# DLRM interaction and top MLP with one-hot lookups for some tables

A Trainium2 kernel in raw Bass, and a series of changes to it. Each change is traced through the code, then its result is given.

The kernel handles 512 batch rows per block as four 128-row tiles, gathering most fields by indirect DMA into `rows` and looking the `PICKED` tables up with one-hot matmuls one block ahead. The tensor engine transposes the gathered fields into `ps_t[0]` and `ps_t[1]`, the vector engine moves even groups and the scalar engine odd groups into `xt`, and gram matmuls through `ps_g` then fill `feat`. `feat`, the dense input and the first weights are split into high and low parts for the first layer, and two more layers follow. Nothing is scheduled automatically: each engine runs its own stream, and counting semaphores such as `t_ready`, `t_free`, `l_ready`, `l_free` and `g_free` order every shared buffer. The first weights are staged in `w1_raw`, which lies in the part of `rows` that tiles 2 and 3 use later.

## The inputs

The reference program's inputs, by name, type and shape:

~~~text
r_dense_features: float32 [2048, 128]
ids: int32 [2048, 26]
tbl_0: float32 [1250, 128]
tbl_1: float32 [125000, 128]
tbl_2: float32 [1000, 128]
tbl_3: float32 [1000, 128]
tbl_4: float32 [12500, 128]
tbl_5: float32 [1000, 128]
tbl_6: float32 [12500, 128]
tbl_7: float32 [1000, 128]
tbl_8: float32 [1250, 128]
tbl_9: float32 [1000, 128]
tbl_10: float32 [1250, 128]
tbl_11: float32 [1250, 128]
tbl_12: float32 [1250, 128]
tbl_13: float32 [1000, 128]
tbl_14: float32 [1250, 128]
tbl_15: float32 [1250, 128]
tbl_16: float32 [1250, 128]
tbl_17: float32 [1000, 128]
tbl_18: float32 [1000, 128]
tbl_19: float32 [1000, 128]
tbl_20: float32 [12500, 128]
tbl_21: float32 [1000, 128]
tbl_22: float32 [1000, 128]
tbl_23: float32 [1250, 128]
tbl_24: float32 [1250, 128]
tbl_25: float32 [12500, 128]
W_top1: float32 [607, 512]
b_top1: float32 [512]
W_top2: float32 [512, 256]
b_top2: float32 [256]
W_top3: float32 [256, 1]
~~~

## The kernel

This version passes the check below.

~~~python
from contextlib import ExitStack
import concourse.bass as bass
from concourse import mybir
P = 128
Q = 32
F32 = mybir.dt.float32
F32R = mybir.dt.float32r
I32 = mybir.dt.int32
ACT = mybir.ActivationFunctionType
ALU = mybir.AluOpType
PICKED = (2, 3, 17, 18)
def runs(fields):
    out = []
    for at, f in enumerate(fields):
        if out and out[-1][1] + out[-1][2] == f:
            out[-1][2] += 1
        else:
            out.append([at, f, 1])
    return out
def part(n, places, i):
    return range(n * i // places, n * (i + 1) // places)
def dlrm_tower(nc, dense, ids, ids_t, tables, w_top1, b_top1, w_top2, b_top2, w_top3, out):
    B, D = dense.shape
    F = len(tables)
    NF = F + 1
    H1, H2 = w_top1.shape[1], w_top2.shape[1]
    U = 4
    BS = U * P
    BLOCKS = B // BS
    NG = 4
    NCOL = 28
    CH = NCOL // 4
    UG = 8
    UNITS = P // (NG * UG)
    N1, N2 = H1 // P, H2 // P
    turned = [f for f in range(NF) if f not in PICKED]
    TG = 4
    TGROUPS = -(-len(turned) // TG)
    NT = TGROUPS * U // 2
    NP = len(PICKED)
    V = tables[PICKED[0]].shape[0]
    VC = 8
    VP = V // VC
    RING = 4
    LOOKS = NP * VC
    TILE_LOOKS = 3
    TILE_PLACES = 2 + UNITS
    LAYER_LOOKS = LOOKS - U * TILE_LOOKS
    L1_PLACES = 3
    LAYER_PLACES = 1 + N1 * L1_PLACES + 1 + N1 + 1
    assert all(tables[f].shape[0] == V for f in PICKED) and V == VC * VP and VP <= P and VC % RING == 0
    assert D == P and F < NCOL <= Q and B == BLOCKS * BS and TGROUPS * U % 2 == 0 and BLOCKS > 1
    with ExitStack() as ctx:
        def sb(name, shape, dt=F32):
            return ctx.enter_context(nc.sbuf_tensor(name, shape, dt))
        def psum(name, shape):
            return ctx.enter_context(nc.psum_tensor(name, shape, F32))
        def sem(name):
            return ctx.enter_context(nc.semaphore(name))
        ident = sb("ident", [P, P])
        ids_sb = sb("ids_sb", [P, B // P, F], I32)
        ids_now = sb("ids_now", [P, U, F], I32)
        rows = sb("rows", [P, U, len(turned), D])
        xt = sb("xt", [P, P, Q])
        looked = sb("looked", [P, 2, NP, BS])
        raw = sb("raw", [VP, 2, VC, D])
        tbl_hi = sb("tbl_hi", [VP, 2, VC, D], F32R)
        tbl_lo = sb("tbl_lo", [VP, 2, VC, D], F32R)
        ids_row = sb("ids_row", [P, 2, BS], I32)
        onehot = sb("onehot", [VP, RING, BS], F32R)
        row_no = sb("row_no", [P, VC])
        feat = sb("feat", [P, CH, P])
        feat_hi = sb("feat_hi", [P, CH, BS], F32R)
        feat_lo = sb("feat_lo", [P, CH, BS], F32R)
        x_hi = sb("x_hi", [P, BS], F32R)
        x_lo = sb("x_lo", [P, BS], F32R)
        w1_hi = sb("w1_hi", [P, CH, H1], F32R)
        w1_lo = sb("w1_lo", [P, CH, H1], F32R)
        w1x_hi = sb("w1x_hi", [P, H1], F32R)
        w1x_lo = sb("w1x_lo", [P, H1], F32R)
        w2 = sb("w2", [P, N1, H2])
        w3 = sb("w3", [P, N2])
        b1 = sb("b1", [P, N1])
        b2 = sb("b2", [P, N2])
        h1 = sb("h1", [P, N1, BS])
        h2 = sb("h2", [P, N2, BS])
        y = sb("y", [1, BS])
        late = U - 2
        assert 2 * len(turned) * D >= (CH + 2) * H1
        w1_raw = rows[:, late:U].rearrange("p u f d -> p (u f d)")[:, 0:(CH + 2) * H1]\
            .rearrange("p (c n) -> p c n", n=H1)
        ps_t = [psum(f"ps_t{i}", [P, TG * P]) for i in range(2)]
        ps_g = [psum(f"ps_g{i}", [P, UG, P]) for i in range(2)]
        ps_m, ps_l = psum("ps_m", [P, BS]), psum("ps_l", [P, BS])
        ident_zero, ident_ready = sem("ident_zero"), sem("ident_ready")
        row_no_ready = sem("row_no_ready")
        pads_ready = sem("pads_ready")
        w1_zero, w1_loaded, wx_loaded = sem("w1_zero"), sem("w1_loaded"), sem("wx_loaded")
        wx_summed, w1_hi_ready, w1_lo_ready = sem("wx_summed"), sem("w1_hi_ready"), sem("w1_lo_ready")
        wr_loaded = sem("wr_loaded")
        ids_loaded, ids_copied = sem("ids_loaded"), sem("ids_copied")
        tiles_begun = sem("tiles_begun")
        dense_loaded = [sem(f"dense_loaded{u}") for u in range(U)]
        gathered = [sem(f"gathered{u}") for u in range(U)]
        slot_free = sem("slot_free")
        raw_loaded = [sem(f"raw_loaded{i}") for i in range(2)]
        hi_ready, lo_ready = sem("hi_ready"), sem("lo_ready")
        onehot_ready = sem("onehot_ready")
        onehot_begun = sem("onehot_begun")
        l_ready, l_free = sem("l_ready"), sem("l_free")
        m_ready, m_free = sem("m_ready"), sem("m_free")
        filled = sem("filled")
        t_ready = [sem(f"t_ready{i}") for i in range(2)]
        t_free = [sem(f"t_free{i}") for i in range(2)]
        g_ready = sem("g_ready")
        g_free = [sem(f"g_free{i}") for i in range(2)]
        f_hi_ready, f_lo_ready = sem("f_hi_ready"), sem("f_lo_ready")
        y_stored = sem("y_stored")
        block = ctx.enter_context(nc.Block())
        def pair_row(a, b):
            return D + F + a * (F - 1) - a * (a - 1) // 2 + b - a - 1
        def before(k):
            return 2 if k >= 2 else k + NP - max(x for x in range(NP) if x % 2 == k % 2)
        def turns_done(i, s, u):
            return NT * s + len(range(i, TGROUPS * (u + 1), 2)) + 1
        def tile_looks(u, i):
            return [u * TILE_LOOKS + x for x in part(TILE_LOOKS, TILE_PLACES, i)]
        def layer_looks(i):
            return [U * TILE_LOOKS + x for x in part(LAYER_LOOKS, LAYER_PLACES, i)]
        @block.gpsimd
        def _(pool):
            pool.wait_ge(ident_zero, 1)
            nc.gpsimd.affine_select(out=ident[:, :], in_=ident[:, :], compare_op=ALU.not_equal, fill=1.0,
                                    base=0, pattern=[[-1, P]], channel_multiplier=1).then_inc(ident_ready, 1)
            nc.gpsimd.iota(row_no[:, :], pattern=[[1, VC]], base=0, channel_multiplier=VC,
                           allow_small_or_imprecise_dtypes=True).then_inc(row_no_ready, 1)
            pool.wait_ge(ids_loaded, 16)
            with pool.Fori(0, BLOCKS) as s:
                for u in range(U):
                    pool.wait_ge(slot_free, U * s + u + 1)
                    nc.gpsimd.tensor_copy(ids_now[:, u, :], ids_sb[:, U * s + u, :]).then_inc(ids_copied, 1)
                    pool.wait_ge(ids_copied, U * s + u + 1)
                    pool.sem_inc(tiles_begun, 1)
                    for at, f in enumerate(turned[:-1]):
                        pool.indirect_dma_start(
                            rows[:, u, at, :], None, tables[f],
                            bass.IndirectOffsetOnAxis(ids_now[:, u, f:f + 1], 0)).then_inc(gathered[u], 16)
        @block.sync
        def _(sp):
            def load_lookup(blk, k, first=False):
                b, f = k % 2, PICKED[k]
                if not (first and k < 2):
                    sp.wait_ge(onehot_ready, VC * (NP * blk + k - before(k) + 1))
                src = tables[f].rearrange("(p c) d -> p c d", c=VC)
                most = VP // 16 * 16
                sp.dma_start(raw[0:most, b], src[0:most]).then_inc(raw_loaded[b], 16)
                sp.dma_start(raw[most:VP, b], src[most:VP]).then_inc(raw_loaded[b], 16)
                sp.dma_start(ids_row[:, b, :], ids_t[f:f + 1, bass.ds(blk * BS, BS)].broadcast_to([P, BS]))\
                    .then_inc(raw_loaded[b], 16)
            sp.dma_start(ids_sb[:, :, :], ids.rearrange("(t p) f -> p t f", p=P)).then_inc(ids_loaded, 16)
            for k in range(2):
                load_lookup(0, k, first=True)
            sp.dma_start(w1_raw[:, CH, :], w_top1[0:D, :]).then_inc(wx_loaded, 16)
            sp.dma_start(w1_raw[:, CH + 1, :], w_top1[w_top1.shape[0] - D:, :]).then_inc(wx_loaded, 16)
            sp.wait_ge(w1_zero, 1)
            for a in range(F - 1):
                c, j = a // 4, a % 4
                sp.dma_start(w1_raw[Q * j + a + 1:Q * j + F, c, :],
                              w_top1[pair_row(a, a + 1):pair_row(a, F - 1) + 1, :]).then_inc(w1_loaded, 16)
            for j in range(4):
                n = len(range(j, F, 4))
                sp.dma_start(w1_raw[Q * j + F:Q * j + F + 1, 0:n, :],
                              w_top1[D + j:D + F:4, :].unsqueeze(0)).then_inc(w1_loaded, 16)
            sp.dma_start(w2[:, :, :], w_top2.rearrange("(k p) n -> p k n", p=P)).then_inc(wr_loaded, 16)
            for k in range(N2):
                sp.dma_start(w3[:, k:k + 1], w_top3[k * P:(k + 1) * P, :]).then_inc(wr_loaded, 16)
            for k in range(N1):
                sp.dma_start(b1[:, k:k + 1], b_top1[k * P:(k + 1) * P].unsqueeze(1)).then_inc(wr_loaded, 16)
            for k in range(N2):
                sp.dma_start(b2[:, k:k + 1], b_top2[k * P:(k + 1) * P].unsqueeze(1)).then_inc(wr_loaded, 16)
            for k in range(2, NP):
                load_lookup(0, k, first=True)
            with sp.Fori(0, BLOCKS - 1) as s:
                for k in range(NP):
                    load_lookup(s + 1, k)
            sp.wait_ge(y_stored, 16 * (BLOCKS + 1))
        def move_transposed(eng, copy, parity, s, u, groups):
            for k in groups:
                m = TGROUPS * u + k
                if m % 2 != parity:
                    continue
                group = turned[TG * k:TG * k + TG]
                eng.wait_ge(t_ready[parity], NT * s + m // 2 + 1)
                for at, f, n in runs(group):
                    last = copy(xt[:, :, f:f + n],
                                ps_t[parity][:, at * P:(at + n) * P].rearrange("p (f b) -> p b f", f=n))
                last.then_inc(t_free[parity], 1)
        def move_gram(eng, copy, mine, quads, s, u, v):
            eng.wait_ge(g_ready, UNITS * (U * s + u) + v + 1)
            for q in quads:
                for j in range(4):
                    src = ps_g[v % 2][Q * q:Q * q + Q, :, q * NCOL:(q + 1) * NCOL]\
                        .rearrange("p i (c j) -> p j i c", j=4)[:, j]
                    b = v * NG * UG + q
                    dst = feat[Q * j:Q * j + Q, :, b:b + NG * (UG - 1) + 1:NG].rearrange("p c i -> p i c")
                    last = copy(dst, src)
            last.then_inc(g_free[mine], 1)
        @block.vector
        def _(dve):
            def move_looked(blk, k):
                dve.wait_ge(l_ready, NP * blk + k + 1)
                nc.vector.tensor_copy(looked[:, blk % 2, k, :], ps_l[:, :]).then_inc(l_free, 1)
            def make_onehots(blk, chunks):
                for x in chunks:
                    k, c = divmod(x, VC)
                    b = k % 2
                    if c == 0:
                        dve.wait_ge(hi_ready, NP * blk + k + 1)
                        nc.vector.tensor_tensor(tbl_lo[:, b], raw[:, b], tbl_hi[:, b].bitcast(F32),
                                                ALU.subtract).then_inc(lo_ready, 1)
                    dve.wait_ge(onehot_begun, LOOKS * blk + x + 1)
                    nc.vector.tensor_tensor(onehot[:, c % RING, :], ids_row[0:VP, b, :],
                                            row_no[0:VP, c:c + 1].broadcast_to([VP, BS]),
                                            ALU.is_equal).then_inc(onehot_ready, 1)
                    if c == 0 and k > 0:
                        move_looked(blk, k - 1)
            def block_steps(s, look):
                def split_feat(u):
                    dve.wait_ge(f_hi_ready, U * s + u + 1)
                    nc.vector.tensor_tensor(feat_lo[:, :, u * P:(u + 1) * P], feat[:, :, :],
                                            feat_hi[:, :, u * P:(u + 1) * P].bitcast(F32),
                                            ALU.subtract).then_inc(f_lo_ready, 1)
                for u in range(U):
                    move_transposed(dve, nc.vector.tensor_copy, 0, s, u, range(2))
                    if look:
                        make_onehots(s + 1, tile_looks(u, 0))
                    move_transposed(dve, nc.vector.tensor_copy, 0, s, u, range(2, 4))
                    if look:
                        make_onehots(s + 1, tile_looks(u, 1))
                    move_transposed(dve, nc.vector.tensor_copy, 0, s, u, range(4, TGROUPS))
                    if u > 0:
                        split_feat(u - 1)
                    dve.wait_ge(t_free[1], turns_done(1, s, u))
                    bs = slice(u * P, (u + 1) * P)
                    nc.vector.tensor_tensor(x_lo[:, bs], xt[:, :, F], x_hi[:, bs].bitcast(F32), ALU.subtract)
                    for v in range(UNITS):
                        if look:
                            make_onehots(s + 1, tile_looks(u, 2 + v))
                        if u > 0 and v == 0:
                            dve.wait_ge(f_lo_ready, U * s + u)
                        move_gram(dve, nc.vector.tensor_copy, 0, (0, 1), s, u, v)
                if look:
                    make_onehots(s + 1, layer_looks(0))
                split_feat(U - 1)
                if look:
                    for i in range(1, LAYER_PLACES):
                        make_onehots(s + 1, layer_looks(i))
                    move_looked(s + 1, NP - 1)
                else:
                    for k, (dst, bias) in enumerate([(h1[:, 1], b1[:, 1:2]), (h1[:, 3], b1[:, 3:4]),
                                                     (h2[:, 1], b2[:, 1:2])]):
                        dve.wait_ge(l_ready, NP * BLOCKS + k + 1)
                        nc.vector.tensor_scalar(dst, ps_l[:, :], bias, 0.0, ALU.add, ALU.max)\
                            .then_inc(l_free, 1)
            nc.vector.memset(ident[:, :], 0.0).then_inc(ident_zero, 1)
            dve.sem_inc(slot_free, late)
            dve.sem_inc(t_free[0], 1)
            dve.sem_inc(g_free[0], 2)
            dve.sem_inc(l_free, 1)
            dve.sem_inc(onehot_begun, RING - 1)
            nc.vector.memset(w1_raw[:, 0:CH, :], 0.0).then_inc(w1_zero, 1)
            nc.vector.memset(xt[:, :, NF:Q], 0.0).then_inc(pads_ready, 1)
            dve.wait_ge(row_no_ready, 1)
            make_onehots(0, range(LOOKS))
            dve.wait_ge(wx_loaded, 32)
            nc.vector.tensor_tensor(w1_raw[:, CH, :], w1_raw[:, CH, :], w1_raw[:, CH + 1, :], ALU.add)\
                .then_inc(wx_summed, 1)
            dve.wait_ge(w1_hi_ready, 2)
            nc.vector.tensor_tensor(w1_lo[:, :, :], w1_raw[:, 0:CH, :], w1_hi[:, :, :].bitcast(F32),
                                    ALU.subtract).then_inc(w1_lo_ready, 1)
            nc.vector.tensor_tensor(w1x_lo[:, :], w1_raw[:, CH, :], w1x_hi[:, :].bitcast(F32), ALU.subtract)\
                .then_inc(w1_lo_ready, 1)
            move_looked(0, NP - 1)
            dve.wait_ge(w1_lo_ready, 2)
            dve.sem_inc(slot_free, U - late)
            dve.wait_ge(wr_loaded, 16 * (N1 + N2 + N2 + 1))
            with dve.Fori(0, BLOCKS - 1) as s:
                block_steps(s, True)
            block_steps(BLOCKS - 1, False)
        @block.scalar
        def _(act):
            def split_table(blk, k, first=False):
                b = k % 2
                act.wait_ge(raw_loaded[b], 48 * (len(range(b, NP, 2)) * blk + k // 2 + 1))
                if not (first and k < 2):
                    act.wait_ge(l_ready, NP * blk + k - before(k) + 1)
                nc.scalar.copy(tbl_hi[:, b], raw[:, b]).then_inc(hi_ready, 1)
            def split_tables(blk, chunks, first=False):
                for x in chunks:
                    if x % VC == VC // 2 and x // VC + 1 < NP:
                        split_table(blk, x // VC + 1, first)
            def load_dense(s, u):
                act.dma_start(rows[:, u, len(turned) - 1, :], dense[bass.ds(s * BS + u * P, P), :])\
                    .then_inc(dense_loaded[u], 16)
            def block_steps(s, look):
                def split_feat(u):
                    for i in range(2):
                        act.wait_ge(g_free[i], UNITS * (U * s + u + 1) + 2)
                    nc.scalar.copy(feat_hi[:, :, u * P:(u + 1) * P], feat[:, :, :]).then_inc(f_hi_ready, 1)
                if look:
                    split_table(s + 1, 0)
                for u in range(U):
                    bs = slice(u * P, (u + 1) * P)
                    for i in range(2):
                        if look:
                            split_tables(s + 1, tile_looks(u, i))
                    move_transposed(act, nc.scalar.copy, 1, s, u, range(2))
                    if u > 0:
                        split_feat(u - 1)
                    move_transposed(act, nc.scalar.copy, 1, s, u, range(2, TGROUPS - 2))
                    act.wait_ge(l_free, NP * (s + 1) + 1)
                    for at, f, n in runs(PICKED):
                        last = nc.scalar.copy(xt[:, :, f:f + n],
                                              looked[:, s % 2, at:at + n, bs].rearrange("p f b -> p b f"))
                    last.then_inc(filled, 1)
                    m = TGROUPS * (u + 1) - 1
                    at = len(turned) - 1 - TG * (TGROUPS - 1)
                    act.wait_ge(t_ready[m % 2], NT * s + m // 2 + 1)
                    nc.scalar.copy(x_hi[:, bs], ps_t[m % 2][:, at * P:(at + 1) * P])
                    move_transposed(act, nc.scalar.copy, 1, s, u, range(TGROUPS - 2, TGROUPS))
                    for v in range(UNITS):
                        if look:
                            split_tables(s + 1, tile_looks(u, 2 + v))
                        if v == 0:
                            if u > 0:
                                act.wait_ge(f_lo_ready, U * s + u)
                        move_gram(act, nc.scalar.copy, 1, (2, 3), s, u, v)
                    if look:
                        load_dense(s + 1, u)
                split_feat(U - 1)
                outs = [(h1[:, n], b1[:, n:n + 1]) for n in range(N1)] + [(h2[:, n], b2[:, n:n + 1])
                                                                        for n in range(N2)]
                done = (N1 + N2 + 1) * s
                place = 0
                if look:
                    split_tables(s + 1, layer_looks(0))
                    place = 1
                for k, (dst, bias) in enumerate(outs):
                    if not look and k % 2:
                        continue
                    if look:
                        n = L1_PLACES if k < N1 else N1 // N2
                        if k == N1:
                            n += 1
                        for i in range(n):
                            split_tables(s + 1, layer_looks(place + i))
                        place += n
                    done = done + 1
                    act.wait_ge(m_ready, done)
                    nc.scalar.activation(dst, ps_m[:, :], ACT.Relu, bias=bias).then_inc(m_free, 1)
                if look:
                    split_tables(s + 1, layer_looks(place))
                    assert place + 1 == LAYER_PLACES
                act.wait_ge(m_ready, done + 1)
                act.wait_ge(y_stored, 16 * (s + 1))
                nc.scalar.copy(y[:, :], ps_m[0:1, :]).then_inc(m_free, 1)
                act.wait_ge(m_free, done + 2)
                act.dma_start(out[bass.ds(s * BS, BS), :].rearrange("b o -> o b"), y[:, :]).then_inc(y_stored, 16)
            act.sem_inc(t_free[1], 1)
            act.sem_inc(g_free[1], 2)
            act.sem_inc(m_free, 1)
            act.sem_inc(y_stored, 16)
            for u in range(late):
                load_dense(0, u)
            split_table(0, 0, first=True)
            split_tables(0, range(LOOKS), first=True)
            act.wait_ge(w1_loaded, 16 * (F - 1 + 4))
            nc.scalar.copy(w1_hi[:, :, :], w1_raw[:, 0:CH, :]).then_inc(w1_hi_ready, 1)
            act.wait_ge(wx_summed, 1)
            nc.scalar.copy(w1x_hi[:, :], w1_raw[:, CH, :]).then_inc(w1_hi_ready, 1)
            act.wait_ge(w1_lo_ready, 2)
            for u in range(late, U):
                load_dense(0, u)
            act.wait_ge(wr_loaded, 16 * (N1 + N2 + N2 + 1))
            with act.Fori(0, BLOCKS - 1) as s:
                block_steps(s, True)
            block_steps(BLOCKS - 1, False)
        @block.tensor
        def _(pe):
            def look_up(blk, chunks):
                for x in chunks:
                    k, c = divmod(x, VC)
                    b = k % 2
                    if c == 0:
                        pe.wait_ge(l_free, NP * blk + k + 1)
                        pe.wait_ge(lo_ready, NP * blk + k + 1)
                    pe.wait_ge(onehot_ready, LOOKS * blk + x + 1)
                    nc.tensor.matmul(ps_l[:, :], tbl_hi[:, b, c, :], onehot[:, c % RING, :],
                                     start=(c == 0), stop=False).then_inc(onehot_begun, 1)
                    last = nc.tensor.matmul(ps_l[:, :], tbl_lo[:, b, c, :], onehot[:, c % RING, :],
                                            start=False, stop=(c == VC - 1))
                    if c == VC - 1:
                        last.then_inc(l_ready, 1)
            def block_steps(s, look):
                for u in range(U):
                    pe.wait_ge(dense_loaded[u], 16 * (s + 1))
                    pe.wait_ge(gathered[u], 16 * (len(turned) - 1) * (s + 1))
                    for k in range(TGROUPS):
                        m = TGROUPS * u + k
                        pe.wait_ge(t_free[m % 2], NT * s + m // 2 + 1)
                        for i in range(min(TG, len(turned) - TG * k)):
                            last = nc.tensor.transpose(ps_t[m % 2][:, i * P:(i + 1) * P],
                                                       rows[:, u, TG * k + i, :], ident[:, :])
                        last.then_inc(t_ready[m % 2], 1)
                        if look and k == TGROUPS // 2 - 1:
                            look_up(s + 1, tile_looks(u, 0))
                    if look:
                        look_up(s + 1, tile_looks(u, 1))
                    for i in range(2):
                        pe.wait_ge(t_free[i], turns_done(i, s, u))
                    pe.wait_ge(filled, U * s + u + 1)
                    for v in range(UNITS):
                        for i in range(2):
                            pe.wait_ge(g_free[i], UNITS * (U * s + u) + v + 1)
                        for i in range(UG):
                            b = (v * UG + i) * NG
                            last = nc.tensor.matmul(ps_g[v % 2][:, i, 0:NG * NCOL], xt[:, b:b + NG, :],
                                                    xt[:, b:b + NG, 0:NCOL], start=True, stop=True)
                            if v == 0 and i == 0:
                                last.then_inc(slot_free, 1)
                        last.then_inc(g_ready, 1)
                        if look:
                            look_up(s + 1, tile_looks(u, 2 + v))
                place = 0
                count = [0, 0]
                def layer_place():
                    nonlocal place
                    if look:
                        look_up(s + 1, layer_looks(place))
                    place += 1
                def bank(k):
                    if look or k % 2 == 0:
                        pe.wait_ge(m_free, (N1 + N2 + 1) * s + count[0] + 1)
                        count[0] += 1
                        return ps_m, m_ready
                    pe.wait_ge(l_free, NP * BLOCKS + count[1] + 1)
                    count[1] += 1
                    return ps_l, l_ready
                def results_read():
                    pe.wait_ge(m_free, (N1 + N2 + 1) * s + count[0] + 1)
                    if not look:
                        pe.wait_ge(l_free, NP * BLOCKS + count[1] + 1)
                layer_place()
                pe.wait_ge(f_hi_ready, U * (s + 1))
                for n in range(N1):
                    ps, ready = bank(n)
                    ns = slice(n * P, (n + 1) * P)
                    passes = [(w1x_hi[:, ns], x_hi[:, :]), (w1x_lo[:, ns], x_hi[:, :]), (w1x_hi[:, ns], x_lo[:, :])]
                    for c in range(CH):
                        passes += [(w1_hi[:, c, ns], feat_hi[:, c, :]), (w1_lo[:, c, ns], feat_hi[:, c, :])]
                    first_lo = len(passes)
                    passes += [(w1_hi[:, c, ns], feat_lo[:, c, :]) for c in range(CH)]
                    for i, (w, a) in enumerate(passes):
                        if n == 0 and i == first_lo:
                            pe.wait_ge(f_lo_ready, U * (s + 1))
                        last = nc.tensor.matmul(ps[:, :], w, a, start=(i == 0), stop=(i == len(passes) - 1))
                        if i == len(passes) - 1:
                            last.then_inc(ready, 1)
                        if (i + 1) % (len(passes) // L1_PLACES) == 0:
                            layer_place()
                layer_place()
                results_read()
                for n in range(N2):
                    ps, ready = bank(N1 + n)
                    for k in range(N1):
                        last = nc.tensor.matmul(ps[:, :], w2[:, k, n * P:(n + 1) * P], h1[:, k, :],
                                                start=(k == 0), stop=(k == N1 - 1))
                        if k == N1 - 1:
                            last.then_inc(ready, 1)
                        if k % N2 == N2 - 1:
                            layer_place()
                for _ in range(LAYER_PLACES - place):
                    layer_place()
                results_read()
                ps, ready = bank(N1 + N2)
                for k in range(N2):
                    last = nc.tensor.matmul(ps[0:1, :], w3[:, k:k + 1], h2[:, k, :],
                                            start=(k == 0), stop=(k == N2 - 1))
                last.then_inc(ready, 1)
            look_up(0, range(LOOKS))
            pe.wait_ge(ident_ready, 1)
            pe.wait_ge(pads_ready, 1)
            pe.wait_ge(w1_lo_ready, 2)
            pe.wait_ge(wr_loaded, 16 * (N1 + N2 + N2 + 1))
            with pe.Fori(0, BLOCKS - 1) as s:
                block_steps(s, True)
            block_steps(BLOCKS - 1, False)
_TABLES = 26
_INS = (["r_dense_features", "ids"] + [f"tbl_{f}" for f in range(_TABLES)]
        + ["W_top1", "b_top1", "W_top2", "b_top2", "W_top3"])
def kernel(**inputs):
    import numpy as np
    import concourse.bacc as bacc
    from concourse.bass_utils import run_bass_kernel_spmd
    nc = bacc.Bacc("TRN2", target_bir_lowering=False, num_devices=1)
    given = {name: np.ascontiguousarray(inputs[name]) for name in _INS}
    given["ids_t"] = np.ascontiguousarray(given["ids"].T)
    arrays, ap = {}, {}
    for name, a in given.items():
        arrays[f"in_{name}"] = a
        ap[name] = nc.dram_tensor(f"in_{name}", a.shape, mybir.dt.from_np(a.dtype), kind="ExternalInput").ap()
    out = nc.dram_tensor("out_y", (given["ids"].shape[0], 1), F32, kind="ExternalOutput").ap()
    dlrm_tower(nc, ap["r_dense_features"], ap["ids"], ap["ids_t"], [ap[f"tbl_{f}"] for f in range(_TABLES)],
               ap["W_top1"], ap["b_top1"], ap["W_top2"], ap["b_top2"], ap["W_top3"], out)
    r = run_bass_kernel_spmd(nc, [arrays], core_ids=[0])
    return r.results[0]["out_y"]
~~~

## The check

Each version is built for the chip and then run in the instruction-level simulator with its race detector on. The run must end, and the outputs must be finite and agree with the reference within bounds. A version can fail by a data race (a PSUM bank conflict among them), a semaphore race, a deadlock, NaN or inf, wrong values, a read of memory that it has not written, or a refusal by the build. The simulator fills memory that was never written with NaN and refuses most reads of bytes that still belong to an earlier tile.

## Change 1, to the kernel above

~~~diff
--- before.py
+++ after.py
@@ -43,7 +43,7 @@
     VP = V // VC
     RING = 4
     LOOKS = NP * VC
-    TILE_LOOKS = 3
+    TILE_LOOKS = 1
     TILE_PLACES = 2 + UNITS
     LAYER_LOOKS = LOOKS - U * TILE_LOOKS
     L1_PLACES = 3
@@ -158,27 +158,7 @@
                 sp.dma_start(ids_row[:, b, :], ids_t[f:f + 1, bass.ds(blk * BS, BS)].broadcast_to([P, BS]))\
                     .then_inc(raw_loaded[b], 16)
             sp.dma_start(ids_sb[:, :, :], ids.rearrange("(t p) f -> p t f", p=P)).then_inc(ids_loaded, 16)
-            for k in range(2):
-                load_lookup(0, k, first=True)
-            sp.dma_start(w1_raw[:, CH, :], w_top1[0:D, :]).then_inc(wx_loaded, 16)
-            sp.dma_start(w1_raw[:, CH + 1, :], w_top1[w_top1.shape[0] - D:, :]).then_inc(wx_loaded, 16)
-            sp.wait_ge(w1_zero, 1)
-            for a in range(F - 1):
-                c, j = a // 4, a % 4
-                sp.dma_start(w1_raw[Q * j + a + 1:Q * j + F, c, :],
-                              w_top1[pair_row(a, a + 1):pair_row(a, F - 1) + 1, :]).then_inc(w1_loaded, 16)
-            for j in range(4):
-                n = len(range(j, F, 4))
-                sp.dma_start(w1_raw[Q * j + F:Q * j + F + 1, 0:n, :],
-                              w_top1[D + j:D + F:4, :].unsqueeze(0)).then_inc(w1_loaded, 16)
-            sp.dma_start(w2[:, :, :], w_top2.rearrange("(k p) n -> p k n", p=P)).then_inc(wr_loaded, 16)
-            for k in range(N2):
-                sp.dma_start(w3[:, k:k + 1], w_top3[k * P:(k + 1) * P, :]).then_inc(wr_loaded, 16)
-            for k in range(N1):
-                sp.dma_start(b1[:, k:k + 1], b_top1[k * P:(k + 1) * P].unsqueeze(1)).then_inc(wr_loaded, 16)
-            for k in range(N2):
-                sp.dma_start(b2[:, k:k + 1], b_top2[k * P:(k + 1) * P].unsqueeze(1)).then_inc(wr_loaded, 16)
-            for k in range(2, NP):
+            for k in range(NP):
                 load_lookup(0, k, first=True)
             with sp.Fori(0, BLOCKS - 1) as s:
                 for k in range(NP):
@@ -271,7 +251,7 @@
             nc.vector.memset(w1_raw[:, 0:CH, :], 0.0).then_inc(w1_zero, 1)
             nc.vector.memset(xt[:, :, NF:Q], 0.0).then_inc(pads_ready, 1)
             dve.wait_ge(row_no_ready, 1)
-            make_onehots(0, range(LOOKS))
+            make_onehots(0, range(LOOKS // 2))
             dve.wait_ge(wx_loaded, 32)
             nc.vector.tensor_tensor(w1_raw[:, CH, :], w1_raw[:, CH, :], w1_raw[:, CH + 1, :], ALU.add)\
                 .then_inc(wx_summed, 1)
@@ -280,9 +260,10 @@
                                     ALU.subtract).then_inc(w1_lo_ready, 1)
             nc.vector.tensor_tensor(w1x_lo[:, :], w1_raw[:, CH, :], w1x_hi[:, :].bitcast(F32), ALU.subtract)\
                 .then_inc(w1_lo_ready, 1)
-            move_looked(0, NP - 1)
             dve.wait_ge(w1_lo_ready, 2)
             dve.sem_inc(slot_free, U - late)
+            make_onehots(0, range(LOOKS // 2, LOOKS))
+            move_looked(0, NP - 1)
             dve.wait_ge(wr_loaded, 16 * (N1 + N2 + N2 + 1))
             with dve.Fori(0, BLOCKS - 1) as s:
                 block_steps(s, True)
@@ -373,11 +354,30 @@
             for u in range(late):
                 load_dense(0, u)
             split_table(0, 0, first=True)
-            split_tables(0, range(LOOKS), first=True)
+            act.dma_start(w1_raw[:, CH, :], w_top1[0:D, :]).then_inc(wx_loaded, 16)
+            act.dma_start(w1_raw[:, CH + 1, :], w_top1[w_top1.shape[0] - D:, :]).then_inc(wx_loaded, 16)
+            act.wait_ge(w1_zero, 1)
+            for a in range(F - 1):
+                c, j = a // 4, a % 4
+                act.dma_start(w1_raw[Q * j + a + 1:Q * j + F, c, :],
+                              w_top1[pair_row(a, a + 1):pair_row(a, F - 1) + 1, :]).then_inc(w1_loaded, 16)
+            for j in range(4):
+                n = len(range(j, F, 4))
+                act.dma_start(w1_raw[Q * j + F:Q * j + F + 1, 0:n, :],
+                              w_top1[D + j:D + F:4, :].unsqueeze(0)).then_inc(w1_loaded, 16)
+            act.dma_start(w2[:, :, :], w_top2.rearrange("(k p) n -> p k n", p=P)).then_inc(wr_loaded, 16)
+            for k in range(N2):
+                act.dma_start(w3[:, k:k + 1], w_top3[k * P:(k + 1) * P, :]).then_inc(wr_loaded, 16)
+            for k in range(N1):
+                act.dma_start(b1[:, k:k + 1], b_top1[k * P:(k + 1) * P].unsqueeze(1)).then_inc(wr_loaded, 16)
+            for k in range(N2):
+                act.dma_start(b2[:, k:k + 1], b_top2[k * P:(k + 1) * P].unsqueeze(1)).then_inc(wr_loaded, 16)
+            split_tables(0, range(LOOKS // 2), first=True)
             act.wait_ge(w1_loaded, 16 * (F - 1 + 4))
             nc.scalar.copy(w1_hi[:, :, :], w1_raw[:, 0:CH, :]).then_inc(w1_hi_ready, 1)
             act.wait_ge(wx_summed, 1)
             nc.scalar.copy(w1x_hi[:, :], w1_raw[:, CH, :]).then_inc(w1_hi_ready, 1)
+            split_tables(0, range(LOOKS // 2, LOOKS), first=True)
             act.wait_ge(w1_lo_ready, 2)
             for u in range(late, U):
                 load_dense(0, u)
~~~

The change issues the weight and bias loads from the scalar queue, does block 0's lookups in two halves around the `w1` split, and lowers `TILE_LOOKS` to 1. Two things are to be checked: whether the reordered prologue waits on `hi_ready`, `l_ready`, `w1_hi_ready` and `wx_loaded` form no cycle, and whether every read of `w1_raw` precedes the loads into `rows` that `slot_free` and `w1_lo_ready` admit.

Each half now has 16 one-hots. The first half needs `hi_ready` 1 and 2; both splits precede ACT's `w1_loaded` wait, and the `w1_zero` wait between them is met before `make_onehots`. Table 2, split at x = 12, needs `l_ready` 1 and a load gated at `onehot_ready` 8. `wx_loaded` gets its 32 from two loads ACT issues before the `w1_zero` wait. The vector engine raises `wx_summed` before it waits for `w1_hi_ready` 2, and ACT waits for `wx_summed` between its two copies. Table 3 needs `l_ready` 2 and `onehot_ready` 16, which the first half supplies, so the second half's `hi_ready` 3 and 4 arrive. Every wait points backward.

`w1_raw` lies in `rows[:, late:U]`, slots 2 and 3. `w1_hi_ready` 2 covers ACT's two reads; the subtractions, queued behind the sum, raise `w1_lo_ready` to 2. Only then does `dve.sem_inc(slot_free, U - late)` lift `slot_free` from 2 to 4. ACT's `load_dense` for those slots and the tensor engine's `slot_free` increments also stand behind `w1_lo_ready`.

Verdict: it passes the check.

Result: the version passed the check.

## Change 2, on top of change 1

~~~diff
--- before.py
+++ after.py
@@ -8,7 +8,7 @@
 I32 = mybir.dt.int32
 ACT = mybir.ActivationFunctionType
 ALU = mybir.AluOpType
-PICKED = (2, 3, 17, 18)
+PICKED = (2, 3)
 def runs(fields):
     out = []
     for at, f in enumerate(fields):
@@ -43,7 +43,7 @@
     VP = V // VC
     RING = 4
     LOOKS = NP * VC
-    TILE_LOOKS = 1
+    TILE_LOOKS = 3
     TILE_PLACES = 2 + UNITS
     LAYER_LOOKS = LOOKS - U * TILE_LOOKS
     L1_PLACES = 3
~~~

The change picks two tables in place of four, which makes `TGROUPS` 7, and sets `TILE_LOOKS` to 3. Two things are to be checked: whether the `x_lo` subtraction is ordered after the write of `xt[:, :, F]` in every tile, whichever engine moves that group, and whether the scalar engine's `x_hi` copy reads `ps_t[m % 2]` before the tensor engine refills it.

Seven groups a tile make the last group `m` = 7u + 6, even in tiles 0 and 2. There the vector engine writes `xt[:, :, F]` and raises `t_free[0]`, while the wait before `x_lo` is on `t_free[1]`. In tiles 1 and 3 ACT moves the group and the wait covers it. In tile 0 no wait orders `x_lo` behind that copy: a fault.

The next write of `ps_t[0]` is `m` = 8. Before tile 0's grams the tensor engine waits for `t_free[1]` at `turns_done(1, s, 0)`, whose last count is ACT's copy of group 5, queued behind the `x_hi` copy. No refill comes early.

The `x_hi` read itself breaks. In block 0's tile 0 it waits for `t_ready[0]` 4, and the vector engine's copy of group 6 waits for the same count. ACT has no wait on `t_free[0]`. The Trainium skill's PSUM page says two engines on one bank and quadrant collide, reads included. `x_lo` needs `t_free[1]`, raised behind `x_hi`, so this collision is met first.

Verdict: it fails with a data race.

Result: the version failed with a data race.

~~~text
PsumBankConflict: PSUM bank conflict (core 0): Activation READ(ps_t0) and the earlier DVE READ(ps_t0) both use PSUM bank 0, partitions 0-31, and nothing orders them: the earlier instruction is DVE instruction #33 and engine Activation is only synchronized with DVE instructions through #32. Two engines may not access one 2048-byte PSUM bank within the same 32-partition quadrant at the same time, reads included and whether or not their bytes overlap (here partitions 0-127 on DVE and 0-127 on Activation): the bank is one single-ported RAM per partition and the hardware does not arbitrate. On trn2 the NEFF runs to completion and NRT reports TRAINIUM_NC_ERROR_TYPE_PSUM_COLLISION (NRT_EXEC_COMPLETED_WITH_ERR, code 1004), a colliding read can return corrupted data and a colliding Activation or DVE write is mostly dropped; measured for every pairing of a PE write, an Activation read or write and a DVE read or write in one block, clean across quadrants and across banks. Order the two with a semaphore wait, or put them on different banks. (neuron-cc's scheduler fences such pairs, in a pass concourse does not run; Tile serializes the accesses to each PSUM bank.)
[cut]
~~~

## Change 3, on top of change 1

~~~diff
--- before.py
+++ after.py
@@ -8,7 +8,7 @@
 I32 = mybir.dt.int32
 ACT = mybir.ActivationFunctionType
 ALU = mybir.AluOpType
-PICKED = (2, 3, 17, 18)
+PICKED = (2, 3)
 def runs(fields):
     out = []
     for at, f in enumerate(fields):
~~~

The change picks two tables in place of four and leaves `TILE_LOOKS` at 1, so 25 fields are transposed in seven groups per tile. Two things are to be checked: whether the wait before `x_lo` covers the copy that writes `xt[:, :, F]` at either parity of the last group, and whether `t_free` keeps `ps_t[m % 2]` intact until `x_hi` has been copied.

With 25 fields the seventh group holds only field 26, at `m` = 6, 13, 20 and 27. At 13 and 27 ACT copies it and raises `t_free[1]`, which `x_lo` awaits. At 6 and 20 the vector engine copies it. In tile 0 `x_lo` is the next vector operation, and its `t_free[1]` count of 4 says nothing about that copy; the VectorE page of the Trainium skill says same-engine order alone does not make such a read safe.

For the bank's lifetime, `t_free[0]`, past its initial increment, counts only the vector engine's copies. But ACT copies `x_hi` before group 5, and the tensor engine needs group 5's `t_free[1]` before tile 0's grams, so `m` = 8 refills `ps_t[0]` later.

The copy into `x_hi` still shares its moment. It is released by the fourth `t_ready[0]` increment, and so is the vector engine's copy of group 6 from the same `ps_t[0]` bank. No semaphore passes between the two reads, so two engines can be in one bank at once. `x_lo` cannot start until ACT has gone past `x_hi`, so the bank conflict precedes the stale read.

Verdict: it fails with a data race.

Result: the version failed with a data race.

~~~text
PsumBankConflict: PSUM bank conflict (core 0): Activation READ(ps_t0) and the earlier DVE READ(ps_t0) both use PSUM bank 0, partitions 0-31, and nothing orders them: the earlier instruction is DVE instruction #31 and engine Activation is only synchronized with DVE instructions through #30. Two engines may not access one 2048-byte PSUM bank within the same 32-partition quadrant at the same time, reads included and whether or not their bytes overlap (here partitions 0-127 on DVE and 0-127 on Activation): the bank is one single-ported RAM per partition and the hardware does not arbitrate. On trn2 the NEFF runs to completion and NRT reports TRAINIUM_NC_ERROR_TYPE_PSUM_COLLISION (NRT_EXEC_COMPLETED_WITH_ERR, code 1004), a colliding read can return corrupted data and a colliding Activation or DVE write is mostly dropped; measured for every pairing of a PE write, an Activation read or write and a DVE read or write in one block, clean across quadrants and across banks. Order the two with a semaphore wait, or put them on different banks. (neuron-cc's scheduler fences such pairs, in a pass concourse does not run; Tile serializes the accesses to each PSUM bank.)
[cut]
~~~

## Change 4, on top of change 1

~~~diff
--- before.py
+++ after.py
@@ -8,7 +8,7 @@
 I32 = mybir.dt.int32
 ACT = mybir.ActivationFunctionType
 ALU = mybir.AluOpType
-PICKED = (2, 3, 17, 18)
+PICKED = (2, 3, 17)
 def runs(fields):
     out = []
     for at, f in enumerate(fields):
~~~

The change picks three tables in place of four, an odd number for the two-deep table buffers, and puts the prologue's `LOOKS // 2` boundary inside a table. Two things are to be checked: whether `before(k)` and the `raw_loaded` counts match the last user of each `raw` and `tbl_hi` buffer across blocks, and whether the prologue halves issue each `split_table` before `make_onehots` needs its `hi_ready`.

With three tables, buffer 0 serves tables 0 and 2 and buffer 1 serves table 1. `before(0)` is 0 + 3 - 2 = 1, `before(1)` is 3 and `before(2)` is 2, the distances back to each buffer's last user. For table 0 of block `blk`, SP waits for `onehot_ready` 24 * `blk` and ACT for `l_ready` 3 * `blk`: all of the block before, whose last table held buffer 0. Table 1 needs one table fewer, and table 2 needs table 0 of its own block. The `raw_loaded` waits count 48 a load, with two loads a block in buffer 0 and one in buffer 1.

`LOOKS // 2` is 12, between one-hots 11 and 12 of table 1. ACT's first half splits tables 0 and 1, so one-hots 0 to 11 find `hi_ready` 1 and 2. Its second half meets x = 12 and splits table 2, needing `l_ready` 1 and a load gated at `onehot_ready` 8, both met by the first half. That split precedes ACT's `w1_lo_ready` wait, so one-hot 16 finds `hi_ready` 3.

Verdict: it passes the check.

Result: the version passed the check.
